# A change to a kernel

A Trainium2 kernel in raw Bass. Each change is traced through the code before it is run; then its result is given, and at the end why.

## The inputs

From the reference program:

~~~python
kernel_name = 'mk_seq_postln_d1_jaxref_r8_7b13cb'
~~~

The reference program's inputs, by name, type and shape:

~~~text
L0_attn_hidden_states: float32 [4, 512, 512]
L0_attn_Wq: float32 [512, 512]
L0_attn_Wk: float32 [128, 512]
L0_attn_Wv: float32 [128, 512]
L0_attn_Wo: float32 [512, 512]
L0_ffn_w1: float32 [1792, 512]
L0_ffn_mean_w1: float32 [1792, 512]
L0_ffn_w2: float32 [512, 1792]
L0_ffn_mean_w2: float32 [512, 1792]
L0_ffn_w3: float32 [1792, 512]
L0_ffn_mean_w3: float32 [1792, 512]
~~~

## The kernel

This version passes the check below. Parts that the changes do not touch are left out, as marked.

~~~python
from contextlib import ExitStack
import numpy as np
import concourse.bass as bass
from concourse import mybir
F32 = mybir.dt.float32
F32R = mybir.dt.float32r
BF16 = mybir.dt.bfloat16
ALU = mybir.AluOpType
ACT = mybir.ActivationFunctionType
AX_X = mybir.AxisListType.X
P = 128
B, S, D = 4, 512, 512
NH, NKV, HD = 32, 8, 16
GH = NH // NKV
F = 1792
KT = D // P
QT = S // P
NT = F // P
SCALE = float(HD) ** -0.5
EPS = 1e-5
MASKED = -3.0e38
ROWS = 6 * HD
Q_PARTS = (0, 0, 1, 1, 0, 2)
K_PARTS = (0, 1, 0, 1, 2, 0)
U1 = [(0, 0, 4), (1, 0, 2), (1, 2, 2)] + [(t, h, 1) for t in (2, 3) for h in range(GH)]
U2 = [(t, h, 1) for t in (0, 1) for h in range(GH)] + [(2, 0, 2), (2, 2, 2), (3, 0, 4)]
NU = len(U1)
LAST2 = [max(n for n, u in enumerate(U2) if u[0] == t) for t in range(QT)]
LAG = 2
NCO = NT
V_TILE, K_TILE = 5, 4
PROJECT = {0: (V_TILE, "cur"), 1: (2, "cur"), 2: (3, "cur"), 4: (0, "nxt"), 5: (K_TILE, "nxt"), 6: (1, "nxt")}
PROJECT_AT = (3, 5, 7, 8)
TURN = {1: 0, 3: 1}
ROPES = {1: 3, 2: 4, 4: 5, 5: 6, 6: 7}
SPLIT_X = {(2, 10): (0, 1), (3, 9): (2,), (3, 10): (3,)}
FIRST = ((K_TILE, 0), (0, 1), (1, 2))
N_ROPE = 5
OUT_STEP = 4
# ... lines 40 to 54 left out
    def __init__(self, b, prev, cur, nxt):
        self.b, self.prev, self.cur, self.nxt = b, prev, cur, nxt
        self.uses = uses(prev, cur, nxt)
        first, full = len(uses(False, True, True)), len(uses(True, True, True))
        if prev and cur and nxt:
            self.g0, self.parity = b * full + (len(FIRST) + first - full), (len(FIRST) + first) % 2
        else:
            self.g0 = len(FIRST) + (first + 2 * full if prev else 0) + (0 if cur else len(uses(True, True, False)))
            self.parity = self.g0 % 2
        assert full % 2 == 0
    def has(self, who):
        return {"prev": self.prev, "cur": self.cur, "nxt": self.nxt}[who]
    def use(self, what, st):
        n = self.uses.get((what, st))
        return None if n is None else (self.g0 + n, (self.parity + n) % 2)
    def behind(self, st, lag):
        g = st - lag
        if g >= 0:
            return (self.b * NKV + g, g) if self.cur else None
        return (self.b * NKV + g, g + NKV) if self.prev else None
    def tile(self, st, lag):
        g = self.behind(st, lag)
        if g is None or g[1] % 2 == 0:
            return None
        d = st - lag
        j = (d - 1) // 2
        return (self.b * KT + j, j % KT, self.b + j // KT)
def split_tile(sec, st):
    k = {0: 0, 1: 1, 3: 2, 4: 3}.get(st)
    return None if k is None or not sec.prev else ((sec.b - 1) * KT + k, k)
class Run:
    def __init__(self, eng, section):
        self.eng, self.section = eng, section
BANKS_P1, BANK_P2, BANK_O, BANK_G = (0, 1, 5), 2, 4, 6
def hold(eng, semaphore, value, passed):
    eng.wait_ge(semaphore, value)
    if not isinstance(value, int):
        eng.sem_inc(passed, 1)
def layer(nc, xt, x, wqkv, wo, wall, cos, sin, ident, identf, mask, out):
    with ExitStack() as top:
        def sem(name):
            return top.enter_context(nc.semaphore(name))
# ... lines 97 to 115 left out
        p1_free = sem("p1_free")
        max_split = sem("max_split")
        max_part = sem("max_part")
        max_in = sem("max_in")
        p2_done = sem("p2_done")
# ... lines 121 to 143 left out
        t_high = sem("t_high")
        t_out = sem("t_out")
# ... lines 146 to 148 left out
        w_out = sem("w_out")
        gu_done = sem("gu_done")
        sig_out = sem("sig_out")
        h_out = sem("h_out")
        y_done = sem("y_done")
        y_free = sem("y_free")
        fchain = sem("fchain")
        var2_out = sem("var2_out")
        std2_out = sem("std2_out")
        shift2_out = sem("shift2_out")
        normed = sem("normed")
        normed_late = sem("normed_late")
        stored = sem("stored")
        passed = sem("passed")
        PS = top.enter_context(nc.psum_tensor("PS", [P, 8, 512], F32))
        y = top.enter_context(nc.sbuf_tensor("y", [P, B * QT, D], F32))
        idf = top.enter_context(nc.sbuf_tensor("idf", [P, P], F32))
        asum = top.enter_context(nc.sbuf_tensor("asum", [P, 3, NCO], F32))
        csum = top.enter_context(nc.sbuf_tensor("csum", [P, 4], F32))
        coef = top.enter_context(nc.sbuf_tensor("coef", [P, 4], F32))
        onesf = top.enter_context(nc.sbuf_tensor("onesf", [P, P], F32))
        bnst = top.enter_context(nc.sbuf_tensor("bnst", [P, QT, 6], F32))
        mv = top.enter_context(nc.sbuf_tensor("mv", [P, QT, 2], F32))
        sd = top.enter_context(nc.sbuf_tensor("sd", [P, QT], F32))
        mean = top.enter_context(nc.sbuf_tensor("mean", [P, QT], F32))
        shift = top.enter_context(nc.sbuf_tensor("shift", [P, QT], F32))
        rs = top.enter_context(nc.sbuf_tensor("rs", [P, QT], F32))
        BANK_Y = 4
        PAIRS = NT // 2
        UNITS = 2 * B
        def turn_bank(n):
            return n % 2 + (2 if n >= (B - 1) * KT else 0)
        o_dram = nc.dram_tensor("o_dram", (KT, 2 * GH, 2 * HD, S), F32, kind="Internal").ap()
        inv_dram = nc.dram_tensor("inv_dram", (KT, 2 * GH, S), F32, kind="Internal").ap()
        k_dram = nc.dram_tensor("k_dram", (3, HD, NKV, S), BF16, kind="Internal").ap()
        with ExitStack() as ctx:
            def sb(name, shape, dt):
                return ctx.enter_context(nc.sbuf_tensor(name, shape, dt))
            NC = NH * HD + 2 * NKV * HD
            NM = 3 * GH * QT
            woH, woL = sb("woH", [P, KT, D], F32R), sb("woL", [P, KT, D], F32R)
            idb, mk = sb("idb", [P, P], BF16), sb("mk", [P, P], BF16)
            Oe = sb("Oe", [P, S], F32)
            Oc = sb("Oc", [P, KT, S], F32)
            den, inv = sb("den", [P, 2 * GH * S // P], F32), sb("inv", [P, 2 * GH * S // P], F32)
            Inv = sb("Inv", [P, S], F32)
            OH, OL = sb("OH", [P, KT, S], F32R), sb("OL", [P, KT, S], F32R)
            negM = sb("negM", [P, 2, GH, QT], F32)
            negR = sb("negR", [P, GH, QT], F32)
            mp_all = sb("mp", [P, P], BF16)
            mp = mp_all[:, 0:NM].rearrange("p (a h t) -> p a h t", a=3, h=GH)
            mT = sb("mT", [NM, P], BF16)
            with ExitStack() as first:
                def sb1(name, shape, dt):
                    return first.enter_context(nc.sbuf_tensor(name, shape, dt))
                wqH, wqL = sb1("wqH", [P, KT, NC], F32R), sb1("wqL", [P, KT, NC], F32R)
                xH, xL = sb1("xH", [P, KT, S], F32R), sb1("xL", [P, KT, S], F32R)
                xraw = sb1("xraw", [P, 2, S], F32)
                cs, sn = sb1("cs", [P, S], F32), sb1("sn", [P, S], F32)
                vT = sb1("vT", [P, S], F32)
                rp = sb1("rp", [P, 2, S], F32)
                co = sb1("co", [P, 2, 2, 512], F32)
                parts = sb1("parts", [P, 3, S], BF16)
                Qs, Ks = sb1("Qs", [P, NH, S], BF16), sb1("Ks", [P, NKV, S], BF16)
                Pt = sb1("Pt", [P, 2, GH, S], F32)
                V = sb1("V", [P, QT, NKV, 2 * HD], F32)
            XH, XL = sb("XH", [P, KT, B, S], F32R), sb("XL", [P, KT, B, S], F32R)
            Wr, WH, WL = [], [], []
            for i in range(2):
                Wr.append(sb(f"Wr{i}", [P, 3, 2, 512], F32))
                WH.append(sb(f"WH{i}", [P, 3, 512], F32R))
                WL.append(sb(f"WL{i}", [P, 3, 512], F32R))
            sg = sb("sg", [P, 2, S], F32)
            hH, hL = sb("hH", [P, 2, S], F32R), sb("hL", [P, 2, S], F32R)
            hb, hf = sb("hb", [P, S], F32), sb("hf", [P, S], F32)
            raw = Qs[:].rearrange("p h s -> p (h s)").bitcast(F32)
            Q0 = NH * S // 2 - KT * (NC + D)
            raw_q = raw[:, Q0:Q0 + KT * NC].rearrange("p (k n) -> p k n", k=KT)
            raw_o = raw[:, Q0 + KT * NC:].rearrange("p (k n) -> p k n", k=KT)
            def g_bank(parity):
                return PS[:, BANK_G + parity, :]
            def sections(run):
                run.section(Section(0, False, True, True))
                for b in range(1, B - 1):
                    run.section(Section(b, True, True, True))
                run.section(Section(B - 1, True, True, False))
                run.section(Section(B, True, False, False))
            with nc.Block() as block:
                @block.sync
                def _(sp):
                    for k in range(KT):
                        if k < 2:
                            sp.dma_start(xraw[:, k], xt[0, :, k, :]).then_inc(xt_in[k], 16)
                        sp.dma_start(raw_q[:, k], wqkv[:, k]).then_inc(wq_in[k], 16)
                    for k in range(2, KT):
                        sp.wait_ge(xsplit, k - 1)
                        sp.dma_start(xraw[:, k % 2, :], xt[0, :, k, :]).then_inc(xt_in[k % 2], 16)
                    for dst, src in ((cs[:], cos), (sn[:], sin), (idb[:], ident), (mk[:], mask), (idf[:], identf),
                                     (raw_o, wo)):
                        sp.dma_start(dst, src).then_inc(raw_in, 16)
                    def load(i, par):
                        for t in range(3):
                            sp.dma_start(Wr[par][:, t], wall[t, i]).then_inc(w_in[par], 16)
                    def load_xt(b, k):
                        hold(sp, xsplit, b * KT + k - 1, passed)
                        sp.dma_start(xraw[:, k % 2, :], xt[b, :, k, :]).then_inc(xt_in[k % 2], 16)
                    def load_co(b, c):
                        hold(sp, co_abs, b * NCO + c + 1, passed)
                        sp.dma_start(co[:, c % 2], wall[b, c]).then_inc(co_in[c % 2], 16)
                    def stack_q(i, r, part, done):
                        hold(sp, done, r + 1, passed)
                        for n in range(6):
                            if Q_PARTS[n] == part:
                                sp.dma_start(Qs[HD * n:HD * (n + 1), 8 * i:8 * i + 8, :],
                                             parts[:, part, :]).then_inc(q_in[i], 16)
                    def keep_k(r, part, done):
                        hold(sp, done, r + 1, passed)
                        sp.dma_start(k_dram[part], parts[:, part, :]).then_inc(k_kept, 16)
                    def stack_k(b, half):
                        hold(sp, k_kept, b * 48, passed)
                        h = slice(4 * half, 4 * half + 4)
                        for n in range(6):
                            sp.dma_start(Ks[HD * n:HD * (n + 1), h, :], k_dram[K_PARTS[n], :, h, :]).then_inc(k_in[half], 16)
                    def stacks(tile, b, r, part):
                        done = (hi_out, mid_out, lo_out)[part]
                        if tile == K_TILE and isinstance(r, int) and r == 0:
                            sp.wait_ge(done, 1)
                            for n in range(6):
                                if K_PARTS[n] == part:
                                    sp.dma_start(Ks[HD * n:HD * (n + 1), :, :], parts[:, part, :]).then_inc(k_in[0], 16)
                        elif tile == K_TILE:
                            keep_k(r, part, done)
# ... lines 281 to 284 left out
                    def section(sec):
                        b = sec.b
                        for st in range(NKV):
                            if not sec.cur and st == 0:
                                sp.wait_ge(p2_done, (B * NKV - 2) * NU)
                                load(0, 0)
                            if sec.nxt and st < NCO // 2:
# ... lines 292 to 315 left out
                            if m:
                                hold(sp, g_free, m[0] + 3, passed)
                                h = GH * sec.behind(st, 1)[1]
                                sp.dma_start(Qs[ROWS:ROWS + 3, h:h + GH, :], mT[:]).then_inc(max_in, 16)
                            t = sec.tile(st, 4)
                            if t:
# ... lines 322 to 330 left out
                            t = sec.tile(st, 3)
# ... lines 332 to 342 left out
                            t = sec.tile(st, 4)
                            if t:
                                hold(sp, o_norm, t[0] + 1, passed)
                                hold(sp, inv_kept, t[0] * 16 + 16, passed)
                                sp.dma_start(Inv[:], inv_dram[t[1]].unsqueeze(1).broadcast_to([2 * GH, HD, S])
                                             ).then_inc(inv_in, 16)
                            if not sec.cur and st == 4:
# ... lines 350 to 361 left out
                    for n in range(2):
                        for done, count, t in ((normed, (B - 1) * QT, n), (normed_late, 0, n + 2)):
                            sp.wait_ge(done, count + n + 1)
                            sp.dma_start(out[B - 1, :, t, :], y[:, (B - 1) * QT + t, :]).then_inc(stored, 16)
                    sp.wait_ge(stored, (B - 1 + QT) * 16)
                @block.gpsimd
                def _(pool):
                    def weight_diff(it, par):
                        pool.wait_ge(w_in[par], (it + 1) * 48)
                        for t in range(3):
                            w = Wr[par][:, t]
                            pool.tensor_tensor(w[:, 0], w[:, 0], w[:, 1], ALU.subtract).then_inc(w_diff, 1)
                    def split_max(g):
                        m = negM[:, g[1] % 2]
                        hold(pool, max_in, g[0] * 16 + 16, passed)
                        hold(pool, p1_free, g[0] * NU + NU + 3, passed)
                        pool.tensor_copy(mp[:, 0], m).then_inc(max_part, 1)
                        pool.wait_ge(max_part, g[0] * 3 + 1)
                        pool.tensor_tensor(negR[:], m, mp[:, 0], ALU.subtract).then_inc(max_part, 1)
                        hold(pool, max_part, g[0] * 3 + 2, passed)
                        pool.tensor_copy(mp[:, 1], negR[:]).then_inc(max_part, 1)
                        pool.wait_ge(max_part, g[0] * 3 + 3)
                        pool.tensor_tensor(mp[:, 2], negR[:], mp[:, 1], ALU.subtract).then_inc(max_split, 1)
                    def rope_add(r, n):
                        pool.wait_ge(g_free, n + 3)
                        pool.tensor_tensor(rp[:, 0], rp[:, 0], rp[:, 1], ALU.add).then_inc(added, 1)
                    def remainder(r):
                        pool.wait_ge(hi_out, r + 1)
                        pool.tensor_tensor(rp[:, 1], rp[:, 0], parts[:, 0], ALU.subtract).then_inc(rest, 1)
                    def low(r):
                        pool.wait_ge(mid_out, r + 1)
                        pool.tensor_tensor(parts[:, 2], rp[:, 1], parts[:, 1], ALU.subtract).then_inc(lo_out, 1)
                    def split_x(b, k):
                        pool.wait_ge(xhigh, b * KT + k + 1)
                        pool.tensor_tensor(xL[:, k], xraw[:, k % 2], xH[:, k].bitcast(F32), ALU.subtract
                                           ).then_inc(xsplit, 1)
                    def diff(b, c):
                        pool.wait_ge(co_in[c % 2], (b * (NCO // 2) + c // 2 + 1) * 16)
                        pool.tensor_tensor(co[:, c % 2, 0], co[:, c % 2, 0], co[:, c % 2, 1],
                                           ALU.subtract).then_inc(co_diff, 1)
                    def section(sec):
                        b = sec.b
                        for st in range(NKV):
# ... lines 405 to 415 left out
                            t = sec.tile(st, 5)
# ... lines 417 to 426 left out
                            if t:
                                pool.wait_ge(o_high, t[0] + 1)
                                pool.tensor_tensor(OL[:, t[1]], Oc[:, t[1]], OH[:, t[1]].bitcast(F32), ALU.subtract
                                                   ).then_inc(o_split, 1)
                            if sec.nxt and st in (2, 3):
# ... lines 432 to 435 left out
                        if sec.prev:
                            pool.wait_ge(std_out, b)
                            pool.tensor_tensor(shift[:], mean[:], rs[:], ALU.mult).then_inc(shift_out, 1)
                    for k in range(KT):
                        split_x(0, k)
# ... lines 441 to 444 left out
                    for b in range(B):
                        pool.wait_ge(std2_out, b + 1)
                        pool.tensor_tensor(shift[:], mean[:], rs[:], ALU.mult).then_inc(shift2_out, 1)
                @block.scalar
                def _(act):
                    def sign(n3, par, t):
                        act.wait_ge(w_diff, n3 + t + 1)
                        act.activation(Wr[par][:, t, 0], Wr[par][:, t, 0], ACT.Sign).then_inc(w_sign, 1)
                    def sigmoid(n, par):
                        act.wait_ge(gu_done, n * 2 + 1)
                        act.wait_ge(h_out, n + 1)
                        act.activation(sg[:, par], PS[:, 2 * par, :], ACT.Sigmoid).then_inc(sig_out, 1)
                    def std(b):
                        act.wait_ge(var2_out, b + 1)
                        act.activation(rs[:], sd[:], ACT.Sqrt).then_inc(std2_out, 1)
                        act.wait_ge(shift2_out, b + 1)
                        for t in range(QT if b < B - 1 else 2):
                            yt = y[:, b * QT + t, :]
                            act.activation(yt, yt, ACT.Identity, bias=shift[:, t:t + 1], scale=rs[:, t:t + 1]
                                           ).then_inc(normed, 1)
                    def pair(it, first, last):
                        for u in range(UNITS):
                            i, b = u // B, u % B
# ... lines 468 to 477 left out
                    def turned_high(n):
                        act.wait_ge(t_done, n + 1)
                        act.activation(XH[:, n % KT, n // KT, :], PS[:, turn_bank(n), :], ACT.Copy).then_inc(t_high, 1)
                    def begin_ffn():
                        sigmoid(0, 0)
                        sigmoid(1, 1)
                    def high(r):
                        act.wait_ge(added, r + 1)
                        act.activation(parts[:, 0], rp[:, 0], ACT.Copy).then_inc(hi_out, 1)
                    def middle(r):
                        act.wait_ge(rest, r + 1)
                        act.activation(parts[:, 1], rp[:, 1], ACT.Copy).then_inc(mid_out, 1)
                    def exp_unit(g, n):
                        t, h, m = U2[n]
                        w = S - P * t
                        act.wait_ge(p2_done, g[0] * NU + n + 1)
                        if h == 0:
                            act.wait_ge(pv_done, g[0] * QT + t + 1)
                        act.activation(Pt[:, t % 2, h:h + m, P * t:S],
                                       PS[:, BANK_P2 + (g[1] * NU + n) % 2, 0:m * w].rearrange("p (m w) -> p m w", m=m),
                                       ACT.Exp, scale=SCALE).then_inc(exped, 1)
                    def o_copy(g):
                        act.wait_ge(pv_done, g[0] * QT + QT + 2)
                        act.wait_ge(o_kept, g[0] * 16 + 16)
                        act.activation(Oe[:], PS[:, BANK_O, :], ACT.Copy).then_inc(o_out, 1)
                    def abs_sum(b, c):
                        act.wait_ge(co_diff, b * NCO + c + 1)
                        act.activation(co[:, c % 2, 1], co[:, c % 2, 0], ACT.Abs,
                                       accum_out=asum[:, b, c:c + 1]).then_inc(co_abs, 1)
                    def section(sec):
                        b = sec.b
                        for st in range(NKV):
# ... lines 510 to 513 left out
                            for n in range(NU):
# ... lines 515 to 530 left out
                                if n == 7 and st == 7 and sec.prev:
                                    act.wait_ge(var_out, b)
                                    act.activation(rs[:], sd[:], ACT.Sqrt).then_inc(std_out, 1)
                                if not sec.cur and st < 2 and n in (2, 4, 6, 8):
                                    turned_high(4 * st + n // 2 - 1)
# ... lines 536 to 569 left out
                def _(dve):
                    flinks = [0, 0]
                    def flink(ins):
                        ins.then_inc(fchain, 1)
                        flinks[1] += 1
                        return flinks[0] + flinks[1]
                    def weights(n3, par, t):
                        dve.wait_ge(w_sign, n3 + t + 1)
                        w = Wr[par][:, t]
                        a = flink(dve.scalar_tensor_tensor(out=w[:, 0], in0=w[:, 0], scalar=coef[:, t:t + 1],
                                                          in1=w[:, 1], op0=ALU.mult, op1=ALU.add))
                        dve.wait_ge(fchain, a)
                        a = flink(dve.tensor_copy(WH[par][:, t], w[:, 0]))
                        dve.wait_ge(fchain, a)
                        dve.tensor_tensor(WL[par][:, t], w[:, 0], WH[par][:, t].bitcast(F32),
                                          ALU.subtract).then_inc(w_out, 1)
                    def silu(n, par):
                        dve.wait_ge(sig_out, n + 1)
                        a = flink(dve.tensor_tensor(hb[:], PS[:, 2 * par, :], sg[:, par], ALU.mult))
                        dve.wait_ge(fchain, a)
                        dve.wait_ge(gu_done, n * 2 + 2)
                        a = flink(dve.tensor_tensor(hf[:], PS[:, 2 * par + 1, :], hb[:], ALU.mult))
                        dve.wait_ge(fchain, a)
                        a = flink(dve.tensor_copy(hH[:, par], hf[:]))
                        dve.wait_ge(fchain, a)
                        dve.tensor_tensor(hL[:, par], hf[:], hH[:, par].bitcast(F32), ALU.subtract).then_inc(h_out, 1)
                    def accumulate(n, b):
                        for t in range(QT):
                            yt = y[:, b * QT + t, :]
                            dve.wait_ge(y_done, n * QT + t + 1)
                            dve.wait_ge(y_free, n * QT + t + 1)
                            dve.tensor_tensor(yt, PS[:, BANK_Y + t, :], yt, ALU.add).then_inc(y_free, 1)
                    def norm(n, b):
                        for t in range(QT):
# ... lines 604 to 613 left out
                        dve.wait_ge(fchain, a)
                        dve.reciprocal(sd[:], sd[:]).then_inc(var2_out, 1)
                        if b == B - 1:
                            dve.wait_ge(std2_out, b + 1)
                            for t in (2, 3):
                                yt = y[:, b * QT + t, :]
                                dve.tensor_scalar(yt, yt, mv[:, t, 0:1], rs[:, t:t + 1], ALU.subtract,
                                                  ALU.mult).then_inc(normed_late, 1)
                    def pair(it, first, last):
                        if not first:
                            flinks[:] = [(it - 1) * FCH_PAIR + FCH_START, 0]
                        for u in range(UNITS):
# ... lines 626 to 631 left out
                            if first and u == 0:
                                weights(3, 1, 2)
                            elif b < 3 and not (last and i == 1) and not (first and i == 0):
                                weights(it * 6 + 3 * i + 3, (i + 1) % 2, b)
                            accumulate(n, b)
                            if last and i == 1:
                                norm(n, b)
                        assert first or last or flinks[1] == FCH_PAIR
                        assert not first or flinks[1] == FCH_START
                    FCH_PAIR = 3 * UNITS + 2 * 6
                    FCH_START = 1 + 2 * 3 + 3 + FCH_PAIR
                    def turned_low(n):
                        dve.wait_ge(t_high, n + 1)
                        dve.tensor_tensor(XL[:, n % KT, n // KT, :], PS[:, turn_bank(n), :],
                                          XH[:, n % KT, n // KT, :].bitcast(F32), ALU.subtract).then_inc(t_out, 1)
                    def coefficients():
                        dve.wait_ge(co_abs, 3 * NCO + 2)
                        flink(dve.tensor_reduce(csum[:, 0:3], asum[:], AX_X, ALU.add))
                    def means():
                        dve.wait_ge(coef_ps, 1)
                        dve.tensor_scalar(coef[:, 0:3], PS[:, 0, 0:3], 1.0 / (F * D), None, ALU.mult).then_inc(coef_out, 1)
                        dve.wait_ge(coef_out, 1)
                    def begin_ffn():
                        weights(0, 0, 2)
                        silu(0, 0)
                        silu(1, 1)
                    links = [0, 0]
                    def link(ins):
                        ins.then_inc(chain, 1)
                        links[1] += 1
                        return links[0] + links[1]
                    def high_x(b, k):
                        dve.wait_ge(xt_in[k % 2], (b * 2 + k // 2 + 1) * 16)
                        dve.tensor_copy(xH[:, k, :], xraw[:, k % 2, :]).then_inc(xhigh, 1)
                    def rope_products(r, use, i):
                        ps, half = g_bank(use[1]), P // 2
                        if i == 0:
                            dve.wait_ge(g_done, use[0] + 1)
                            if not isinstance(r, int) or r:
                                dve.wait_ge(lo_out, r)
                            dve.tensor_tensor(rp[:, 0], ps, cs[:], ALU.mult)
                        elif i == 1:
                            dve.tensor_tensor(rp[0:half, 1], ps[half:P, :], sn[0:half, :], ALU.mult)
                        else:
                            dve.tensor_tensor(rp[half:P, 1], ps[0:half, :], sn[half:P, :], ALU.mult).then_inc(g_free, 1)
                    def maxima(g, n):
                        t, h, m = U1[n]
                        w = P * (t + 1)
                        dve.wait_ge(p1_done, g[0] * NU + n + 1)
                        dve.tensor_reduce(negM[:, g[1] % 2, h:h + m, t],
                                          PS[:, BANKS_P1[(g[1] * NU + n) % 3], 0:m * w].rearrange("p (m w) -> p m w", m=m),
                                          AX_X, ALU.max, negate=True).then_inc(p1_free, 1)
                    def max_copy(g, use):
                        dve.wait_ge(g_done, use[0] + 1)
                        dve.wait_ge(max_in, g[0] * 16 + 16)
                        dve.tensor_copy(mT[:], g_bank(use[1]).bitcast(BF16)[0:NM, 0:P]).then_inc(g_free, 1)
                    def turn_copy(half, use):
                        dve.wait_ge(g_done, use[0] + 1)
                        dve.tensor_copy(V[:, :, 4 * half:4 * half + 4, 0:HD],
                                        g_bank(use[1])[:, 0:2 * P].rearrange("p (t h d) -> p t h d", t=QT, d=HD)
                                        ).then_inc(g_free, 1)
                    def add_out(b, t, use):
                        yt = y[:, b * QT + t, :]
                        if t == 0:
                            dve.wait_ge(xn_in, B * 16)
                        dve.wait_ge(g_done, use[0] + 1)
                        dve.tensor_tensor(yt, g_bank(use[1]), yt, ALU.add).then_inc(g_free, 1)
                    def statistics(b, t, use):
                        yt = y[:, b * QT + t, :]
                        hold(dve, g_free, use[0] + 3, passed)
                        a = link(dve.bn_stats(bnst[:, t], yt))
                        hold(dve, chain, a, passed)
                        a = link(dve.bn_aggr(mv[:, t], bnst[:, t]))
                        if t == QT - 1:
                            dve.wait_ge(chain, a)
                            dve.tensor_scalar(mean[:], mv[:, :, 0], -1.0, None, ALU.mult)
                            a = link(dve.tensor_scalar(sd[:], mv[:, :, 1], EPS, None, ALU.add))
                            dve.wait_ge(chain, a)
                            dve.reciprocal(sd[:], sd[:]).then_inc(var_out, 1)
                    def first_tile(r, n):
                        for i in range(3):
                            rope_products(r, (n, n % 2), i)
                        dve.wait_ge(g_free, n + 3)
                        dve.tensor_tensor(rp[:, 0], rp[:, 0], rp[:, 1], ALU.add).then_inc(added, 1)
                        dve.wait_ge(hi_out, r + 1)
                        dve.tensor_tensor(rp[:, 1], rp[:, 0], parts[:, 0], ALU.subtract).then_inc(rest, 1)
                        dve.wait_ge(mid_out, r + 1)
                        dve.tensor_tensor(parts[:, 2], rp[:, 1], parts[:, 1], ALU.subtract).then_inc(lo_out, 1)
                    CH_SECTION = 2 * QT + 1
                    CH_FIRST = 2 * KT
                    def section(sec):
# ... lines 723 to 728 left out
                        for st in range(NKV):
                            g = (b * NKV + st, st) if sec.cur else None
                            t = sec.tile(st, 4)
                            for n in range(NU):
# ... lines 733 to 741 left out
                                if n in at and sec.use("out", at[n][0]):
                                    of = at[n][0]
                                    (add_out, statistics)[at[n][1]](b - 1, of - OUT_STEP, sec.use("out", of))
                                    if not sec.cur and n == 2 and of < OUT_STEP + 2:
                                        weights(3, 1, of - OUT_STEP)
                                if n == (4 if st == 7 else 3) and sec.use("max", st):
                                    max_copy(sec.behind(st, 1), sec.use("max", st))
                                if n == 4 and t:
                                    dve.wait_ge(den_in, t[0] * 16 + 16)
# ... lines 751 to 754 left out
                                if not sec.prev and st == 1 and n in (2, 4, 6, 8):
                                    k = n // 2 - 1
                                    a = link(dve.tensor_copy(woH[:, k], raw_o[:, k]))
                                    dve.wait_ge(chain, a)
                                    dve.tensor_tensor(woL[:, k], raw_o[:, k], woH[:, k].bitcast(F32), ALU.subtract
                                                      ).then_inc(wsplit, 1)
                                if sec.nxt and (st, n) in SPLIT_X:
# ... lines 762 to 773 left out
                            if not sec.cur and st == 2:
                                for n in range(2 * KT, 3 * KT):
                                    if n % 2 == 0:
                                        weights(0, 0, n // 2 - KT)
                                    turned_low(n)
                            if not sec.cur and st == 3:
                                begin_ffn()
                            if st == NKV - 1 and sec.prev:
                                dve.wait_ge(std_out, b)
                                for t in (2, 3):
                                    yt = y[:, (b - 1) * QT + t, :]
                                    dve.tensor_scalar(yt, yt, mv[:, t, 0:1], rs[:, t:t + 1], ALU.subtract,
                                                      ALU.mult).then_inc(x1_out, 1)
                        assert not full or links[1] == CH_SECTION
                    dve.memset(V[:], 1.0).then_inc(ready0, 1)
                    dve.memset(Ks[:], 1.0).then_inc(ready0, 1)
                    dve.memset(mp_all[:], 0.0).then_inc(ready0, 1)
                    dve.memset(onesf[:], 1.0).then_inc(ready0, 1)
                    for ring in (g_free, exped, pv_done, co_abs, h_out):
                        dve.sem_inc(ring, 2)
                    for ring, free in ((p1_free, 3), (o_out, 1), (o_norm, 1), (o_kept, 16), (max_in, 16), (o_split, 4),
                                       (y_free, 16)):
                        dve.sem_inc(ring, free)
                    for k in range(KT):
                        high_x(0, k)
                        dve.wait_ge(wq_in[k], 16)
                        a = link(dve.tensor_copy(wqH[:, k], raw_q[:, k]))
                        dve.wait_ge(chain, a)
                        dve.tensor_tensor(wqL[:, k], raw_q[:, k], wqH[:, k].bitcast(F32), ALU.subtract).then_inc(wsplit, 1)
                    dve.wait_ge(raw_in, 6 * 16)
                    dve.wait_ge(wsplit, KT)
                    for n, (_, r) in enumerate(FIRST):
                        first_tile(r, n)
                    sections(Run(dve, section))
                    pair(0, True, False)
                    with dve.Fori(1, PAIRS - 1) as it:
                        pair(it, False, False)
                    pair(PAIRS - 1, False, True)
                @block.tensor
                def _(pe):
                    def three(dst, stH, stL, moH, moL, k, n):
                        pe.matmul(dst, stH, moH, start=(k == 0), stop=False)
                        pe.matmul(dst, stH, moL, start=False, stop=False)
                        return pe.matmul(dst, stL, moH, start=False, stop=(k == n - 1))
                    def gate_up(n, n3, par, wpar, b):
                        pe.wait_ge(h_out, n + 1)
                        for t in range(2):
                            pe.wait_ge(w_out, n3 + t + 1)
                            for k in range(KT):
                                c = slice(P * k, P * (k + 1))
                                m = three(PS[:, 2 * par + t, :], WH[wpar][:, t, c], WL[wpar][:, t, c],
                                          XH[:, k, b, :], XL[:, k, b, :], k, KT)
                            m.then_inc(gu_done, 1)
                    def down(n, n3, par, wpar):
                        pe.wait_ge(h_out, n + 3)
                        pe.wait_ge(w_out, n3 + 3)
                        for t in range(QT):
                            pe.wait_ge(y_free, n * QT + t + 13)
                            c = slice(P * t, P * (t + 1))
                            three(PS[:, BANK_Y + t, :], hH[:, par, c], hL[:, par, c], WH[wpar][:, 2], WL[wpar][:, 2],
                                  0, 1).then_inc(y_done, 1)
                    def pair(it, first, last):
                        for u in range(UNITS):
                            i, n, v = u // B, it * UNITS + u, u + 1
                            if first and u == 0:
                                pass
                            elif v < UNITS:
                                if first and v == B - 1:
                                    turn_last()
                                gate_up(n + 1, it * 6 + 3 * (v // B), v % 2, v // B, v % B)
                            elif not last:
                                gate_up(n + 1, it * 6 + 6, 0, 0, 0)
                            down(n, it * 6 + 3 * i, u % 2, i)
                    def turn_x1(n):
                        k, b = n % KT, n // KT
                        for t in range(QT):
                            m = pe.transpose(PS[:, turn_bank(n), P * t:P * (t + 1)], y[:, b * QT + t, P * k:P * (k + 1)],
                                             idf[:])
                        m.then_inc(t_done, 1)
                    def turn_early(n):
                        if n >= 2:
                            pe.wait_ge(t_out, n - 1)
                        turn_x1(n)
                    def turn_last():
                        pe.wait_ge(h_out, 4)
                        pe.wait_ge(x1_out, B * QT)
                        for n in range((B - 1) * KT, B * KT):
                            pe.wait_ge(t_out, n - 1)
                            turn_x1(n)
                        pe.wait_ge(t_out, B * KT)
                    def begin_ffn():
                        pe.wait_ge(t_out, (B - 1) * KT)
                        gate_up(0, 0, 0, 0, 0)
                        pe.wait_ge(exped, B * NKV * NU + 2)
                        gate_up(1, 0, 1, 0, 1)
                    def project(b, tile, use, k):
                        if k == 0:
                            pe.wait_ge(g_free, use[0] + 1)
                        pe.wait_ge(xsplit, b * KT + k + 1)
                        c = slice(P * tile, P * (tile + 1))
                        m = three(g_bank(use[1]), wqH[:, k, c], wqL[:, k, c], xH[:, k], xL[:, k], k, KT)
                        if k == KT - 1:
                            m.then_inc(g_done, 1)
                    def turn(half, use, v_use):
                        hold(pe, g_free, use[0] + 1, passed)
                        hold(pe, g_free, v_use + 3, passed)
                        rows = slice(64 * half, 64 * half + 64)
                        for t in range(QT):
                            m = pe.transpose(g_bank(use[1])[:, 64 * t:64 * (t + 1)], vT[rows, P * t:P * (t + 1)],
                                             idf[rows, rows])
                        m.then_inc(g_done, 1)
                    def pass1(g, n):
                        t, h0, m = U1[n]
                        w = P * (t + 1)
                        bank = PS[:, BANKS_P1[(g[1] * NU + n) % 3], :]
                        pe.wait_ge(p1_free, g[0] * NU + n + (3 if g[1] + n == 0 else 1))
                        for i in range(m):
                            pe.matmul(bank[:, i * w:(i + 1) * w], Qs[0:ROWS, GH * g[1] + h0 + i, P * t:P * (t + 1)],
                                      Ks[0:ROWS, g[1], 0:w], start=True, stop=False)
                            last = pe.matmul(bank[:, (i + 1) * w - P:(i + 1) * w], idb[:], mk[:], start=False, stop=True)
                        last.then_inc(p1_done, 1)
                    def max_transpose(g, use):
                        pe.wait_ge(max_split, g[0] + 1)
                        pe.wait_ge(g_free, use[0] + 1)
                        pe.transpose(g_bank(use[1]).bitcast(BF16)[:, 0:P], mp_all[:], idb[:]).then_inc(g_done, 1)
                    def pass2(g, n):
                        t, h0, m = U2[n]
                        w = S - P * t
                        bank = PS[:, BANK_P2 + (g[1] * NU + n) % 2, :]
                        pe.wait_ge(exped, g[0] * NU + n + 1)
                        if n == 0:
                            pe.wait_ge(max_in, g[0] * 16 + 32)
                        for i in range(m):
                            pe.matmul(bank[:, i * w:(i + 1) * w], Ks[0:ROWS + 3, g[1], P * t:P * (t + 1)],
                                      Qs[0:ROWS + 3, GH * g[1] + h0 + i, P * t:S], start=True, stop=False)
                            last = pe.matmul(bank[:, i * w:i * w + P], mk[:], idb[:], start=False, stop=True)
                        last.then_inc(p2_done, 1)
                    def pv(g, t):
                        if t == 0:
                            pe.wait_ge(o_out, g[0] + 1)
                        pe.wait_ge(exped, g[0] * NU + LAST2[t] + 3)
                        for h in range(GH):
                            last = pe.matmul(PS[32 * h:32 * (h + 1), BANK_O, P * t:S], V[:, t, g[1], :],
                                             Pt[:, t % 2, h, P * t:S], start=(t == 0), stop=(t == QT - 1),
                                             tile_position=(0, 32 * h))
                        last.then_inc(pv_done, 1)
                    def project_out(b, t, use, k):
                        if k == 0:
                            pe.wait_ge(g_free, use[0] + 1)
                            if t == 0:
                                pe.wait_ge(wsplit, 2 * KT)
                        pe.wait_ge(o_split, b * KT + k + 5)
                        c = slice(P * t, P * (t + 1))
                        m = three(g_bank(use[1]), OH[:, k, c], OL[:, k, c], woH[:, k], woL[:, k], k, KT)
                        if k == KT - 1:
                            m.then_inc(g_done, 1)
                    def section(sec):
                        b = sec.b
                        for st in range(NKV):
# ... lines 933 to 941 left out
                            up, out_use = sec.use("project", st), sec.use("out", st)
                            for n in range(NU):
                                if g1:
                                    pass1(g1, n)
# ... lines 946 to 954 left out
                                if not sec.cur and st < 2 and n in (2, 4, 6, 8):
                                    m = 4 * st + n // 2 - 1
                                    if m == 0:
                                        pe.wait_ge(p1_free, B * NKV * NU + 3)
                                        pe.wait_ge(x1_out, (B - 1) * QT)
                                    turn_early(m)
# ... lines 961 to 973 left out
                            if not sec.cur and st == 1:
                                pe.wait_ge(fchain, 1)
                                pe.wait_ge(t_out, 2 * KT)
                                pe.matmul(PS[:, 0, 0:3], onesf[:], csum[:, 0:3], start=True, stop=True).then_inc(coef_ps, 1)
                            if not sec.cur and st == 2:
                                pe.wait_ge(coef_out, 1)
# ... lines 980 to 1007 left out
    def up(w):
        return w.reshape(NT, P, KT, P).transpose(0, 3, 2, 1).reshape(NT, P, D)
    def down(w):
        return w.T.reshape(NT, P, D)
# ... lines 1012 to 1014 left out
def constants():
    inv = (1.0 / 10000.0 ** (np.arange(0, HD, 2, dtype=np.float32) / HD)).astype(np.float32)
    ang = np.outer(np.arange(S, dtype=np.float32), inv).astype(np.float32)
    rows = np.repeat(ang.T, 8, axis=0)
    cos = np.concatenate([np.cos(rows), np.cos(rows)], axis=0)
    sin = np.concatenate([-np.sin(rows), np.sin(rows)], axis=0)
    return {"cos": cos.astype(np.float32), "sin": sin.astype(np.float32),
            "ident": np.eye(P, dtype=np.float32).astype(mybir.dt.np(BF16)), "identf": np.eye(P, dtype=np.float32),
            "mask": np.where(np.tri(P, dtype=bool), np.float32(0), np.float32(MASKED)).astype(mybir.dt.np(BF16))}
_ORDER = ("xt", "x", "wqkv", "wo", "wall", "cos", "sin", "ident", "identf", "mask")
def kernel(**inputs):
    from concourse import bacc
    from concourse.bass_utils import run_bass_kernel_spmd
    arrays = {**lay_out({k: np.asarray(v) for k, v in inputs.items()}), **constants()}
    arrays = {k: np.ascontiguousarray(arrays[k]) for k in _ORDER}
    nc = bacc.Bacc("TRN2", target_bir_lowering=False, num_devices=1)
    args = [nc.dram_tensor(k, a.shape, mybir.dt.from_np(a.dtype), kind="ExternalInput").ap() for k, a in arrays.items()]
    out = nc.dram_tensor("out", (B, P, QT, D), F32, kind="ExternalOutput").ap()
    layer(nc, *args, out)
    r = run_bass_kernel_spmd(nc, [arrays], core_ids=[0])
    return r.results[0]["out"].transpose(0, 2, 1, 3).reshape(B, S, D)
~~~

## The check

Each version is built for the chip and then run in the instruction-level simulator with its race detector on. The run must end, and the outputs must be finite and agree with the reference within bounds. A version can fail by a data race, a semaphore race, a deadlock, NaN or inf, wrong values, a read of memory that it has not written, or a refusal by the build. The simulator fills memory that was never written with NaN and refuses most reads of bytes that still belong to an earlier tile. The race detector takes semaphore waits and drains, with what follows from them, as order. Queue order serves between TensorE's matmuls and transposes, except in the row-tile case below; on another engine it does not order a compute instruction's write after an earlier compute instruction's read, whatever the distance. It also counts as data races, when nothing orders them, two engines on one PSUM bank and 32-partition quadrant, reads included; two matmuls from different row tiles of one tiling mode into one bank and quadrant; and two Pool instructions in which different Q7 cores both read or both write the same 16 partitions, the cores being counted from each operand's start partition. A wait on an engine's compute instruction covers its earlier compute instructions. Most reads of SBUF or PSUM bytes last written under another tensor's name are refused, padding included.

## Change 1, to the kernel above

~~~diff
--- before.py
+++ after.py
@@ -164,15 +164,11 @@
         y = top.enter_context(nc.sbuf_tensor("y", [P, B * QT, D], F32))
         idf = top.enter_context(nc.sbuf_tensor("idf", [P, P], F32))
         asum = top.enter_context(nc.sbuf_tensor("asum", [P, 3, NCO], F32))
-        csum = top.enter_context(nc.sbuf_tensor("csum", [P, 4], F32))
-        coef = top.enter_context(nc.sbuf_tensor("coef", [P, 4], F32))
+        few = top.enter_context(nc.sbuf_tensor("few", [P, 6, QT], F32))
+        csum, coef, sd, mean, shift, rs = (few[:, n] for n in range(6))
         onesf = top.enter_context(nc.sbuf_tensor("onesf", [P, P], F32))
         bnst = top.enter_context(nc.sbuf_tensor("bnst", [P, QT, 6], F32))
         mv = top.enter_context(nc.sbuf_tensor("mv", [P, QT, 2], F32))
-        sd = top.enter_context(nc.sbuf_tensor("sd", [P, QT], F32))
-        mean = top.enter_context(nc.sbuf_tensor("mean", [P, QT], F32))
-        shift = top.enter_context(nc.sbuf_tensor("shift", [P, QT], F32))
-        rs = top.enter_context(nc.sbuf_tensor("rs", [P, QT], F32))
         BANK_Y = 4
         PAIRS = NT // 2
         UNITS = 2 * B
@@ -187,14 +183,14 @@
             NC = NH * HD + 2 * NKV * HD
             NM = 3 * GH * QT
             woH, woL = sb("woH", [P, KT, D], F32R), sb("woL", [P, KT, D], F32R)
-            idb, mk = sb("idb", [P, P], BF16), sb("mk", [P, P], BF16)
+            idb, mkw = sb("idb", [P, P], BF16), sb("mkw", [P, S], BF16)
+            mk = mkw[:, S - P:S]
             Oe = sb("Oe", [P, S], F32)
             Oc = sb("Oc", [P, KT, S], F32)
             den, inv = sb("den", [P, 2 * GH * S // P], F32), sb("inv", [P, 2 * GH * S // P], F32)
             Inv = sb("Inv", [P, S], F32)
             OH, OL = sb("OH", [P, KT, S], F32R), sb("OL", [P, KT, S], F32R)
             negM = sb("negM", [P, 2, GH, QT], F32)
-            negR = sb("negR", [P, GH, QT], F32)
             mp_all = sb("mp", [P, P], BF16)
             mp = mp_all[:, 0:NM].rearrange("p (a h t) -> p a h t", a=3, h=GH)
             mT = sb("mT", [NM, P], BF16)
@@ -206,6 +202,7 @@
                 xraw = sb1("xraw", [P, 2, S], F32)
                 cs, sn = sb1("cs", [P, S], F32), sb1("sn", [P, S], F32)
                 vT = sb1("vT", [P, S], F32)
+                masked = sb1("masked", [P, 3, S], BF16)
                 rp = sb1("rp", [P, 2, S], F32)
                 co = sb1("co", [P, 2, 2, 512], F32)
                 parts = sb1("parts", [P, 3, S], BF16)
@@ -243,7 +240,7 @@
                     for k in range(2, KT):
                         sp.wait_ge(xsplit, k - 1)
                         sp.dma_start(xraw[:, k % 2, :], xt[0, :, k, :]).then_inc(xt_in[k % 2], 16)
-                    for dst, src in ((cs[:], cos), (sn[:], sin), (idb[:], ident), (mk[:], mask), (idf[:], identf),
+                    for dst, src in ((cs[:], cos), (sn[:], sin), (idb[:], ident), (mk, mask), (idf[:], identf),
                                      (raw_o, wo)):
                         sp.dma_start(dst, src).then_inc(raw_in, 16)
                     def load(i, par):
@@ -377,11 +374,11 @@
                         hold(pool, p1_free, g[0] * NU + NU + 3, passed)
                         pool.tensor_copy(mp[:, 0], m).then_inc(max_part, 1)
                         pool.wait_ge(max_part, g[0] * 3 + 1)
-                        pool.tensor_tensor(negR[:], m, mp[:, 0], ALU.subtract).then_inc(max_part, 1)
+                        pool.tensor_tensor(m, m, mp[:, 0], ALU.subtract).then_inc(max_part, 1)
                         hold(pool, max_part, g[0] * 3 + 2, passed)
-                        pool.tensor_copy(mp[:, 1], negR[:]).then_inc(max_part, 1)
+                        pool.tensor_copy(mp[:, 1], m).then_inc(max_part, 1)
                         pool.wait_ge(max_part, g[0] * 3 + 3)
-                        pool.tensor_tensor(mp[:, 2], negR[:], mp[:, 1], ALU.subtract).then_inc(max_split, 1)
+                        pool.tensor_tensor(mp[:, 2], m, mp[:, 1], ALU.subtract).then_inc(max_split, 1)
                     def rope_add(r, n):
                         pool.wait_ge(g_free, n + 3)
                         pool.tensor_tensor(rp[:, 0], rp[:, 0], rp[:, 1], ALU.add).then_inc(added, 1)
@@ -678,9 +675,12 @@
                         t, h, m = U1[n]
                         w = P * (t + 1)
                         dve.wait_ge(p1_done, g[0] * NU + n + 1)
-                        dve.tensor_reduce(negM[:, g[1] % 2, h:h + m, t],
-                                          PS[:, BANKS_P1[(g[1] * NU + n) % 3], 0:m * w].rearrange("p (m w) -> p m w", m=m),
-                                          AX_X, ALU.max, negate=True).then_inc(p1_free, 1)
+                        for i in range(m):
+                            bank = PS[:, BANKS_P1[(g[1] * NU + n) % 3], i * w:(i + 1) * w]
+                            least = dve.tensor_tensor_reduce(masked[:, (g[1] * NU + n) % 3, i * w:(i + 1) * w], bank,
+                                                             mkw[:, S - w:S], -1.0, -MASKED,
+                                                             ALU.add, ALU.min, negM[:, g[1] % 2, h + i, t:t + 1])
+                        least.then_inc(p1_free, 1)
                     def max_copy(g, use):
                         dve.wait_ge(g_done, use[0] + 1)
                         dve.wait_ge(max_in, g[0] * 16 + 16)
@@ -789,6 +789,7 @@
                     dve.memset(Ks[:], 1.0).then_inc(ready0, 1)
                     dve.memset(mp_all[:], 0.0).then_inc(ready0, 1)
                     dve.memset(onesf[:], 1.0).then_inc(ready0, 1)
+                    dve.memset(mkw[:, 0:S - P], 0.0)
                     for ring in (g_free, exped, pv_done, co_abs, h_out):
                         dve.sem_inc(ring, 2)
                     for ring, free in ((p1_free, 3), (o_out, 1), (o_norm, 1), (o_kept, 16), (max_in, 16), (o_split, 4),
@@ -888,9 +889,8 @@
                         bank = PS[:, BANKS_P1[(g[1] * NU + n) % 3], :]
                         pe.wait_ge(p1_free, g[0] * NU + n + (3 if g[1] + n == 0 else 1))
                         for i in range(m):
-                            pe.matmul(bank[:, i * w:(i + 1) * w], Qs[0:ROWS, GH * g[1] + h0 + i, P * t:P * (t + 1)],
-                                      Ks[0:ROWS, g[1], 0:w], start=True, stop=False)
-                            last = pe.matmul(bank[:, (i + 1) * w - P:(i + 1) * w], idb[:], mk[:], start=False, stop=True)
+                            last = pe.matmul(bank[:, i * w:(i + 1) * w], Qs[0:ROWS, GH * g[1] + h0 + i, P * t:P * (t + 1)],
+                                             Ks[0:ROWS, g[1], 0:w], start=True, stop=True)
                         last.then_inc(p1_done, 1)
                     def max_transpose(g, use):
                         pe.wait_ge(max_split, g[0] + 1)
@@ -906,7 +906,7 @@
                         for i in range(m):
                             pe.matmul(bank[:, i * w:(i + 1) * w], Ks[0:ROWS + 3, g[1], P * t:P * (t + 1)],
                                       Qs[0:ROWS + 3, GH * g[1] + h0 + i, P * t:S], start=True, stop=False)
-                            last = pe.matmul(bank[:, i * w:i * w + P], mk[:], idb[:], start=False, stop=True)
+                            last = pe.matmul(bank[:, i * w:i * w + P], mk, idb[:], start=False, stop=True)
                         last.then_inc(p2_done, 1)
                     def pv(g, t):
                         if t == 0:
~~~

### Trace

1. The diff in order.
 - `few` [P,6,QT] F32 replaces `csum, coef, sd, mean, shift, rs`; each becomes the view `few[:, n]`.
 - `mkw` [P,512] BF16 replaces `mk` [P,128]; `mk` is its columns 384:512. `negR` goes.
 - `masked` [P,3,512] BF16 enters the `first` stack between `vT` and `rp`.
 - The mask DMA and the `pass2` matmul take `mk` as a view.
 - `split_max` writes the residual into `m` (negM) itself.
 - `maxima` becomes m `tensor_tensor_reduce` calls; only the last increments `p1_free`.
 - An unsignalled memset covers `mkw[:, 0:384]`.
 - `pass1` loses its mask matmul; the score matmul gets `stop=True`.

2. `few`. Each view is [P,4], so `coef[:, t:t + 1]`, `csum[:, 0:3]` and `rs[:]` keep their shapes. The six ranges are disjoint 16-byte runs and the name is never shared with other memory. Writers and readers are unchanged.

3. Space, in bytes per partition.
 - Top: y 32768, idf 512, asum 168, few 96, onesf 512, bnst 96, mv 32 = 34184.
 - ctx: woH/woL 16384, idb 256, mkw 1024, Oe 2048, Oc 8192, den/inv 256, Inv 2048, OH/OL 16384, negM 128, mp 256, mT 256 = 47232.
 - `first`: 128000 + 3072 = 131072. The later group (XH, XL 65536; Wr/WH/WL 49152; sg, hH, hL 12288; hb, hf 4096) is also 131072.
 - Total 212488. The Trainium skill's SBUF page gives 224 − 16 = 208 KiB, or 212992 bytes. The slack is a few hundred bytes, with `asum` padded to 192 too. It fits, narrowly; a small further reservation by the builder could not be seen here.

4. `masked` moves everything after `vT` by 3072, so the overlays change. New offsets from the start of the group: masked 51200, rp 54272, co 58368, parts 66560, Qs 69632, Ks 102400, Pt 110592, V 126976 to 131072. Over them lie XL 32768–65536, Wr0 65536–77824, WH0 77824, WL0 83968, Wr1 90112–102400, WH1 to 108544, WL1 to 114688, sg to 118784, hH to 122880, hL to 126976, hb, hf to 131072. Each new pairing needs a check.

5. Does `load(0, 0)` into Wr0 hit live bytes?
 - Wr0 now covers the last 1024 bytes of co (half of `co[:, 1, 1]`), all of parts, and Qs heads 0–7. Its guard is `sp.wait_ge(p2_done, (B * NKV - 2) * NU)` = 330.
 - co: its last writer there is `abs_sum` on ScalarE for batch 2. Exps of the following section come later on that engine; `pass2` waits `exped`, and `p2_done` carries that to sync. A wait on a later compute instruction covers the earlier compute instruction of the same engine.
 - parts: the final query parts go by DMA into Qs for groups 30 and 31. `pass2` of group 29 is issued at step 7 of section 3 (LAG 2), beside `pass1` of group 31, whose operands need those DMAs. The exact `q_in` waits are left out; part 2 of parts already lay under Wr0 before the edit and used the same chain.
 - Heads 0–7 are finished by group 29. No live byte is found.

6. XL over masked, rp and co: `turned_low` writes XL after `t_high`, which follows `t_done`, which follows `pe.wait_ge(p1_free, B * NKV * NU + 3)`. Every maximum has completed by then.

7. The other overlays.
 - WH0/WL0 cover Qs heads 8–19, long read. Wr1 covers heads 20–31 and no longer any Ks; its load line is left out, but it already lay over the last heads.
 - WH1/WL1 cover Ks and Pt[0:4096]. `weights(3, 1, ...)` comes after `add_out`, whose projection needs `o_split` of the last tile, hence all PVs.
 - sg and hH lie in Pt as before; hL takes the rest of Pt. hb and now hf lie on V, whereas hf formerly lay past it. `silu` waits `sig_out`, behind `gu_done`, behind the PE work that used V; hb already needed the same order. All are written under their new names before reading.

8. `mkw`: who writes before the first maximum reads? The DMA fills columns 384:512, and DVE waits `raw_in` 96. The memset carries no increment; the DRAIN alone would not make it visible, by the Trainium skill's VectorE page. However, later DVE copies increment `chain` and `dve.wait_ge(chain, a)` follows, covering the earlier memset. Closed.

9. `maxima` values and shapes.
 - Unit 0: t=0, m=4, w=128, columns 0–512. Unit 1: m=2, w=256. Last: m=1, w=512. All stay within a 1024-byte slot and one bank. `mkw[:, S - w:S]` is zeros then the triangle, the same values the removed matmul added.
 - Scale −1 on the sum, start 3e38, then min gives −max. Masked entries are near 3e38, finite in bf16, so no inf. Even a rounded maximum cancels in the softmax, since the same value enters numerator and denominator.
 - One operand is in PSUM, one in SBUF, both from partition 0; the accumulator is [P,1] F32. Of the outputs, only the elementwise result is bf16. The instruction's builder is not described, so its argument meaning and any precision check remain a residual doubt.

10. Reuse of `masked` slots: unit 3 writes slot 0 after unit 0. `pass1` for 3 waits `p1_free` 4, start 3, so unit 0 has ended; `p1_done` then reaches DVE. Mid-run the same holds. At a section edge, index 87 and index 0 both use slot 0; there the wait is +3, so every earlier unit has ended. The m reads per bank end before the single increment.

11. `pass1` in PSUM: each start clears the bank's bits, but nothing accumulates afterwards, so the four blocks of unit 0 keep their data.

12. In-place `m`. Pool waits `max_part` 3g+1 before the subtract, 3g+2 before the copy, 3g+3 before the last read; the same partitions serve every core. Could maxima of g+2 overwrite negM while Pool still reads? `max_transpose` waits `max_split` g+1, and `max_copy` on DVE at step g+1 waits its `g_done`. DVE therefore passes the final Pool read before group g+2.

13. No fault follows from the printed lines. The riskiest access is the Wr0 load over the shifted co and parts, closed by the `p2_done` 330 wait; the narrow margin and the new instruction's builder come next. The forecast is a pass.

Verdict before the run: it passes the check (chance of passing: 83 in 100).

### Result

The version passed the check. It also gave the right result on a Trainium2 chip.

## Why change 1 passed

A near version failed with a data race:

~~~text
RaceCondition: Single-core race (core 0)
WRITE(XL) without proper synchronization with prior op READ(mkw) which is PE instruction #2548, but this WRITE is only synchronized with PE instructions through #2538.
Prior Instruction I-8861 :  PE Matmult out=[dt.float32@PS_set+1792:[[4096, 128], [1, 128]]] in=[dt.bfloat16@idb_set:[[128, 128], [1, 128]], dt.bfloat16@mkw_set+384:[[512, 128], [1, 128]]] start_tensor_calc=False stop_tensor_calc=True tile_size=(128, 128) tile_position=(0, 0)  update:S[p2_done]++1
[cut]
~~~

From that version to this one:

~~~diff
--- before.py
+++ after.py
@@ -165,13 +165,9 @@
         idf = top.enter_context(nc.sbuf_tensor("idf", [P, P], F32))
         asum = top.enter_context(nc.sbuf_tensor("asum", [P, 3, NCO], F32))
-        csum = top.enter_context(nc.sbuf_tensor("csum", [P, 4], F32))
-        coef = top.enter_context(nc.sbuf_tensor("coef", [P, 4], F32))
+        few = top.enter_context(nc.sbuf_tensor("few", [P, 6, QT], F32))
+        csum, coef, sd, mean, shift, rs = (few[:, n] for n in range(6))
         onesf = top.enter_context(nc.sbuf_tensor("onesf", [P, P], F32))
         bnst = top.enter_context(nc.sbuf_tensor("bnst", [P, QT, 6], F32))
         mv = top.enter_context(nc.sbuf_tensor("mv", [P, QT, 2], F32))
-        sd = top.enter_context(nc.sbuf_tensor("sd", [P, QT], F32))
-        mean = top.enter_context(nc.sbuf_tensor("mean", [P, QT], F32))
-        shift = top.enter_context(nc.sbuf_tensor("shift", [P, QT], F32))
-        rs = top.enter_context(nc.sbuf_tensor("rs", [P, QT], F32))
         BANK_Y = 4
         PAIRS = NT // 2
@@ -188,5 +184,6 @@
             NM = 3 * GH * QT
             woH, woL = sb("woH", [P, KT, D], F32R), sb("woL", [P, KT, D], F32R)
-            idb = sb("idb", [P, P], BF16)
+            idb, mkw = sb("idb", [P, P], BF16), sb("mkw", [P, S], BF16)
+            mk = mkw[:, S - P:S]
             Oe = sb("Oe", [P, S], F32)
             Oc = sb("Oc", [P, KT, S], F32)
@@ -206,6 +203,4 @@
                 cs, sn = sb1("cs", [P, S], F32), sb1("sn", [P, S], F32)
                 vT = sb1("vT", [P, S], F32)
-                mkw = sb1("mkw", [P, S], BF16)
-                mk = mkw[:, S - P:S]
                 masked = sb1("masked", [P, 3, S], BF16)
                 rp = sb1("rp", [P, 2, S], F32)
~~~

The easiest place to break is the lifetime of the mask. `pass1` no longer reads it, but `maxima` reads `mkw`, and `pass2` still runs `pe.matmul(bank[:, i * w:i * w + P], mk, idb[:], ...)` to the last group, with LAG 2, so into the last section.

There `turned_low` already writes XL, which lies over the freed `first` buffers. This version allocates `idb, mkw = sb("idb", [P, P], BF16), sb("mkw", [P, S], BF16)` in `ctx`, outside that overlay.

The near version had `mkw` in `first` after `vT`, at byte 51200 of the overlay to 52224. XL begins at 32768, and its slice for k = 2, b = 1 (n = 6) begins at exactly 51200. The `turned_low` write there (likely; the message names only XL) follows the transpose through `t_done` and `t_high`. That orders PE work before the transpose, not the mask matmul issued after it: the message has PE #2548 reading `mkw_set+384` and incrementing `p2_done`, with XL synchronised only through #2538. Bank 3 at column 256 fits unit 8 of group 31 (likely).

`masked` may stay in the overlay because `pe.wait_ge(p1_free, B * NKV * NU + 3)` ends all maxima first. The rule comes from the check and the message: a wait covers earlier PE instructions, not later ones.

The trace in hindsight. Step 3 placed `mkw` among the `ctx` buffers, which is what decides the case, but did not say why that matters. Step 6 closed `masked` rightly with `p1_free` 355. Step 8 followed only the writes of `mkw` before its first read; no step followed its last read by `pass2` against XL. Step 13 therefore named the Wr0 load riskiest, although the near version broke at `mkw` under XL. The sizes recount to 212488 bytes, and the guard to 330. Step 5 rested on left-out `q_in` waits, step 7 on left-out load lines. The result settles the space margin and the new instruction's arguments and precision.

To carry over. When a constant is placed among buffers that a later phase overlays, find its last reader on every engine and check that the overlaying write waits on that reader or, where the reader is a compute instruction, on a compute instruction or drain issued after it on the same engine; a wait on an earlier instruction of that engine does not cover it.
